# A change to a kernel

A Trainium2 kernel in raw Bass. Each change is traced through the code before it is run; then its result is given, and at the end why.

## The inputs

The reference program's inputs, by name, type and shape:

~~~text
L0_attn_x: float32 [8, 1024, 512]
L0_attn_w_project: float32 [1536, 512]
L0_attn_w_out: float32 [512, 512]
L0_ffn_gate_w: float32 [512, 64]
L0_ffn_bias: float32 [64]
L0_ffn_w_gate: float32 [64, 512, 192]
L0_ffn_w_up: float32 [64, 512, 192]
L0_ffn_w_down: float32 [64, 192, 512]
L0_ffn_ws_gate: float32 [512, 192]
L0_ffn_ws_up: float32 [512, 192]
L0_ffn_ws_down: float32 [192, 512]
~~~

## The kernel

This version passes the check below. Parts that the changes do not touch are left out, as marked.

~~~python
# ... lines 1 to 4 stand in the diff
F32 = mybir.dt.float32
F16 = mybir.dt.float16
BF16 = mybir.dt.bfloat16
U32 = mybir.dt.uint32
ALU = mybir.AluOpType
ACT = mybir.ActivationFunctionType
AX_X = mybir.AxisListType.X
S_X = 16.0
# ... lines 13 to 17 left out
M_HI = 4096.0
BIG = 1.0e30
NO_SLOT = 1.0e6
def sandwich_kernel(nc, x, w_qkv_t, w_out_t, gate_w, bias, w_gate, w_up, w_down, ws_gate, ws_up, ws_down, out):
    NB, SEQ, D = x.shape
    NT = SEQ // P
    C = D // P
    NH = 16
    DH = D // NH
    E = gate_w.shape[1]
    FF = w_gate.shape[2]
    FR = FF - P
    K = 6
    G, KG = 8, 4
    ROUTE_SCALE = 2.5
    CAP = 2 * (512 * K // E)
    TOK = NB * SEQ
# ... lines 35 to 40 left out
    HT = HALF // P
    SM_SCALE = float(DH) ** -0.5 / (S_QK * S_QK)
    LN_SP = 6.931471805599453
    GROUPS = []
    for half in range(2):
        for j in range(0, (half + 1) * HT, 2):
            GROUPS.append((half, [(jj, max(jj, half * HT)) for jj in (j, j + 1)]))
    NG = len(GROUPS)
    def group_blocks(g):
        half, blocks = GROUPS[g]
        res, col = [], 0
        for j, i0 in blocks:
            w = ((half + 1) * HT - i0) * P
            if col // 512 != (col + w - 1) // 512:
                col = (col + 511) // 512 * 512
            res.append((j, i0, w, col))
            col += w
        return res, col
# ... lines 59 to 61 left out
    slot_d = nc.dram_tensor("token_of_slot", (CAP * E, 1), U32, kind="Internal").ap()
    outf = out.rearrange("b s d -> (b s) d")
    xf = x.rearrange("b s d -> (b s) d")
    with ExitStack() as ctx:
        def sb(name, cols, dt=F32, parts=P):
            return ctx.enter_context(nc.sbuf_tensor(name, [parts, cols], dt))
        def sem(name):
            return ctx.enter_context(nc.semaphore(name))
        def view(region, off, cols, dt=F32):
            words = cols * (4 if dt in (F32, U32) else 2) // 4
            ap = region[:, off:off + words]
            return ap if dt == F32 else ap.bitcast(dt)
# ... lines 74 to 91 left out
        stack = sb("stack", NH * SEQ)
        stq = view(stack, 0, NH * SEQ, F16).rearrange("p (h s) -> p h s", h=NH)
        stk = view(stack, NH * SEQ // 2, NH * SEQ, F16).rearrange("p (h s) -> p h s", h=NH)
# ... lines 95 to 97 left out
        p32 = view(pt, 0, 3072).rearrange("p (n c) -> p n c", n=3)
        phl = view(pt, 3072, 3 * 2048, F16).rearrange("p (n l c) -> p n l c", n=3, l=2)
# ... lines 100 to 116 left out
        gex = view(pt, 2048, FF + E)
        grc = view(pt, 2304, FF)
        hid = view(pt, 2496, FF)
# ... lines 120 to 126 left out
        sc_t = sb("sc_t", NT * E)[:, :].rearrange("p (t e) -> p t e", t=NT)
# ... lines 128 to 135 left out
        gmask = sb("gmask", HT * G)
        gneg = sb("gneg", HT * G)
        wsum = sb("wsum", HT)[:, :].rearrange("p (t o) -> p t o", o=1)
        carry = sb("carry", E)
# ... lines 140 to 147 stand in the diff
        TO, TX, AO, FU, DN, TH = 0, 1, 2, 3, 6, 7
        def aux(n, cols=512):
            return bank(4 + n, cols)
        def o_bank(half):
            return bank(6 + half, HT * (2 * DH + 1)).rearrange("p (i c) -> p i c", i=HT)
        class Tiles:
            def __init__(self, first):
                self.first, self.n = first, 0
            def take(self, k=1):
                n = self.n
                self.n += k
                return self.first + n, n % 2
# ... lines 160 to 165 stand in the diff
        N_LOOP = N_S + 2 * N_QUAD + 2 * (N_S + 2) + 2 + 5 * 2
        N_SEQ = N_LOOP + N_OPEN + 4
        TURNS = NT + 2
        tiles_s = [("s", h, j) for h in range(LEAD) for j in range(N_S)]
        at_m = HPC * N_S
# ... lines 171 to 183 left out
        held = {e: sem(f"held_{e}") for e in ("sp", "pool", "dve", "pe")}
        def hold(name, eng, s, value):
            eng.wait_ge(s, value)
            eng.sem_inc(held[name], 1)
        s_const = sem("s_const")
        s_vconst = sem("s_vconst")
# ... lines 190 to 206 left out
        m_comb = sem("m_comb")
        m_hi = sem("m_hi")
        m_rows = sem("m_rows")
# ... lines 210 to 215 stand in the diff
        o_recip = sem("o_recip")
        o_summed = sem("o_summed")
        o_done = sem("o_done")
# ... lines 219 to 237 left out
        ff_exp = sem("ff_exp")
        h_step = sem("h_step")
# ... lines 240 to 249 left out
        wgt_ready = sem("wgt_ready")
        wgt_out = sem("wgt_out")
        slot_ready = sem("slot_ready")
        slot_copied = sem("slot_copied")
        tok_step = sem("tok_step")
        slot_put = sem("slot_put")
        R = 4
        U = 8
        AHEAD = R - 1
        wup = view(stack, 0, R * 2 * C * FF).rearrange("p (n k c f) -> p n k c f", n=R, k=2, c=C)
        wdo = view(stack, R * 2 * C * FF, R * 2 * D).rearrange("p (n k d) -> p n k d", n=R, k=2)
        xg = view(xt_reg, 0, R * XW).rearrange("p (n d) -> p n d", n=R)
        xgT = view(xt_reg, R * XW, 2 * C * CAP).rearrange("p (n c s) -> p n c s", n=2, c=C)
        exg = view(xt_reg, R * XW + 2 * C * CAP, 2 * CAP).rearrange("p (k s) -> p k s", k=2)
        exh = view(xt_reg, R * XW + 2 * C * CAP + 2 * CAP, 2 * 2 * CAP).rearrange("p (n k s) -> p n k s", n=2, k=2)
        oe = view(o_reg, 0, 2 * D).rearrange("p (n d) -> p n d", n=2)
# ... lines 266 to 296 left out
        f_rstd = sem("f_rstd")
        f_norm = sem("f_norm")
        f_sum = sem("f_sum")
        f_out = [sem(f"f_out{n}") for n in range(FS)]
        NF = TOK // (FT * P)
        def experts_sync(sp):
            sp.wait_ge(slot_put, (NB + 1) * 16 * NT * K)
            sp.dma_start(slots[0:CAP, :], slot_d.rearrange("(s e) o -> s (e o)", e=E)).then_inc(idx_in, 16)
            with sp.Fori(0, E // R) as e0_turn:
                e0 = e0_turn * R
                for n in range(R):
                    sp.wait_ge(eo_psum, e0 + n + 1)
                    ups = lambda w: w[bass.ds(e0 + n, 1), :, :].rearrange("o (p c) f -> (o p) c f", c=C)
                    sp.dma_start(wup[:, n, 0, :, :], ups(w_gate)).then_inc(w_in[n], 16)
                    sp.dma_start(wup[:, n, 1, :, :], ups(w_up)).then_inc(w_in[n], 16)
                    down = w_down[bass.ds(e0 + n, 1), :, :].rearrange("o f d -> (o f) d")
                    sp.dma_start(wdo[:, n, 0, :], down[0:P, :]).then_inc(w_in[n], 16)
                    sp.dma_start(wdo[0:FR, n, 1, :], down[P:FF, :]).then_inc(w_in[n], 16)
# ... lines 315 to 335 left out
        def experts_pool(pool):
            g = nc.gpsimd
            def gather(e, n):
                g.tensor_copy(slot_c[0:CAP, n:n + 1], slots[0:CAP, bass.ds(e, 1)]).then_inc(idx_c, 1)
                hold("pool", pool, idx_c, e + 1)
                g.indirect_dma_start(out=xg[0:CAP, n % R, :], out_offset=None, in_=xw_d,
                                     in_offset=bass.IndirectOffsetOnAxis(ap=slot_c[0:CAP, n:n + 1], axis=0),
                                     bounds_check=TOK + P - 1, oob_is_err=True).then_inc(xg_in[n % R], 16)
            def add(e, n, first=False):
                hold("pool", pool, oe_ready, e + 1)
                if not first:
                    hold("pool", pool, added, e * 16)
                    pool.sem_inc(oe_free, 1)
                g.indirect_dma_start(out=y_d, out_offset=bass.IndirectOffsetOnAxis(ap=slot_c[0:CAP, n:n + 1], axis=0),
                                     in_=oe[0:CAP, n % 2, :], in_offset=None, bounds_check=TOK + P - 1,
                                     oob_is_err=True, compute_op=ALU.add).then_inc(added, 16)
# ... lines 352 to 372 left out
            pool.sem_inc(all_added, 1)
            with pool.Fori(0, NF // FS) as i_turn:
                i = i_turn * FS
                for n in range(FS):
                    hold("pool", pool, f_var, i + n + 1)
                    g.tensor_scalar(f_ve[:, n, :], f_mv[:, n, :, 1], EPS, None, ALU.add).then_inc(f_eps, 1)
# ... lines 379 to 381 left out
                    g.tensor_tensor(f_ve[:, n, :], f_mv[:, n, :, 0], f_rs[:, n, :], ALU.mult).then_inc(f_mr, 1)
                    hold("pool", pool, f_mr, i + n + 1)
                    g.tensor_scalar(f_nm[:, n, :], f_ve[:, n, :], -1.0, None, ALU.mult).then_inc(f_rstd, 1)
        def experts_act(act):
# ... lines 386 to 396 left out
            with act.Fori(0, NF // FS) as i_turn:
                i = i_turn * FS
                for n in range(FS):
                    act.wait_ge(f_rstd, i + n + 1)
                    for t in range(FT):
                        ins = a.activation(fy[:, n, t, :], fy[:, n, t, :], ACT.Identity, bias=f_nm[:, n, t:t + 1],
                                           scale=f_rs[:, n, t:t + 1])
                    ins.then_inc(f_norm, 1)
        def experts_dve(dve):
            v = nc.vector
            dve.sem_inc(e_hid, 1)
            with dve.Fori(0, E // R) as e0_turn:
                e0 = e0_turn * R
                for n in range(R):
# ... lines 411 to 414 left out
                    for i, (j, kp) in enumerate(blocks):
                        v.tensor_scalar(exg[0:kp, j, :], exg[0:kp, j, :], 1.0, None, ALU.add).then_inc(e_step, 1)
                    for i, (j, kp) in enumerate(blocks):
                        dve.wait_ge(e_step, k + i + 1)
                        v.reciprocal(exg[0:kp, j, :], exg[0:kp, j, :]).then_inc(e_step, 1)
                    for i, (j, kp) in enumerate(blocks):
                        dve.wait_ge(e_step, k + i + 3)
                        v.tensor_tensor(exh[0:kp, m, j, :], bank(2 + m, CAP, j * CAP)[0:kp], exg[0:kp, j, :],
                                        ALU.mult).then_inc(e_step, 1)
                    for i, (j, kp) in enumerate(blocks):
                        dve.wait_ge(e_step, k + i + 5)
                        ins = v.tensor_tensor(exh[0:kp, m, j, :], bank(2 + m, CAP, (2 + j) * CAP)[0:kp],
                                              exh[0:kp, m, j, :], ALU.mult)
                    ins.then_inc(e_hid, 1)
                    weigh(dve, e0 + n, n)
            def stats(i, n):
                dve.wait_ge(f_in[n], i * (32 // FS) + 32)
                for t in range(FT):
                    ins = v.bn_stats(f_st[:, n, t, :], fy[:, n, t, :])
                ins.then_inc(f_stat, 1)
                hold("dve", dve, f_stat, i + n + 1)
                for t in range(FT):
                    ins = v.bn_aggr(f_mv[:, n, t, :], f_st[:, n, t, :])
                ins.then_inc(f_var, 1)
            def residual(i, n):
                dve.wait_ge(f_norm, i + n + 1)
                v.tensor_tensor(fy[:, n, :, :], fy[:, n, :, :], fx[:, n, :, :], ALU.add).then_inc(f_sum, 1)
# ... lines 442 to 455 left out
        def weigh(dve, e, n):
            dve.wait_ge(eo_psum, R + e + 1)
            dve.wait_ge(oe_free, e + 1)
            nc.vector.tensor_scalar(oe[0:CAP, n % 2, :], bank(4 + n % 2)[0:CAP], xg[0:CAP, n, bass.ds(D + e, 1)], None,
                                    ALU.mult).then_inc(oe_ready, 1)
        def experts_pe(pe):
            mm = nc.tensor.matmul
            pe.drain().then_inc(eo_psum, R)
            def turn(e, n, round_):
                pe.wait_ge(xg_in[n], round_)
                for c in range(C):
                    ins = nc.tensor.transpose(bank(n % 2, CAP, c * CAP), xg[0:CAP, n, c:D:C], ident[0:CAP, 0:CAP])
                ins.then_inc(xgt_psum, 1)
            def up(e, n, round_):
                pe.wait_ge(xgt_sb, e + 1)
                pe.wait_ge(w_in[n], round_)
                for k in range(2):
                    for j, kp in ((0, P), (1, FR)):
                        for c in range(C):
                            ins = mm(bank(2 + n % 2, CAP, (2 * k + j) * CAP)[0:kp], wup[:, n, k, c, j * P:j * P + kp],
                                     xgT[:, n % 2, c, :], start=c == 0, stop=c == C - 1)
                ins.then_inc(up_psum, 1)
# ... lines 478 to 489 left out
            with pe.Fori(0, (E - R) // R) as e0_turn:
# ... lines 491 to 493 left out
            for i in range(R - 2):
                steady(E - R + i, i, E - R)
            up(E - 1, R - 1, (E // R) * 64)
# ... lines 497 to 503 stand in the diff
        wff32 = view(stack, C * 4 * D, C * FW).rearrange("p (c o) -> p c o", c=C)
        wdn32 = view(stack, C * 4 * D + C * FW, 2 * D).rearrange("p (c o) -> p c o", c=2)
# ... lines 506 to 512 stand in the diff
            ln = (lambda t: t) if more else (lambda t: None)
            L = 2 if more else 0
            step(b, 0, tiles_at(b, 0), s=LEAD, sc=LEAD % HPC)
            with eng.Fori(0, 2) as q:
                t = tiles_at(b, q * N_QUAD + N_S)
                for r in range(HPC):
# ... lines 519 to 525 stand in the diff
            at += 2 * (N_S + L)
            step(b, 11, tiles_at(b, at), ln=ln(2), m=3)
            wait_rows(b, 3)
            with eng.Fori(0, 4) as q:
                step(b, q + 12, tiles_at(b, q * L + at + 2 + L), ln=ln(q + 3))
# ... lines 531 to 537 left out
        def _(sp):
# ... lines 539 to 547 left out
            def load_x(n):
                sp.wait_ge(xl_ready, n + 1)
                sp.dma_start(xl_in[:, :], xf[bass.ds(n * P, P), :]).then_inc(x_in, 16)
            def stack_up(b, g, k, n):
                sp.wait_ge(aux_free, n + 1)
                for r, part in enumerate(((0, 0, 1), (0, 1, 0))[k]):
                    for j in range(HPC):
                        sp.dma_start((stq, stk)[k][r * DH:(r + 1) * DH, bass.ds(g * HPC + j, 1), :],
                                     stg[j * DH:(j + 1) * DH, k, part:part + 1, :]).then_inc(stacked[k], 16)
            def rows_up(b, g, n):
                sp.wait_ge(aux_free, n + 2)
                for l in range(2):
                    dst = stq[3 * DH + l:3 * DH + l + 1, bass.ds(g * HPC, HPC), :]
                    sp.dma_start(dst.rearrange("o h (i q) -> o (h i) q", q=P), mrow[0:HPC * NT, l, :]).then_inc(m_rows, 16)
            sp.wait_ge(s_const, N_CONST)
# ... lines 563 to 575 stand in the diff
                for kind, *what in items:
                    if kind == "in order":
                        continue
                    n, _ = tiles.take(2 if kind in ("ln", "rows") else 1)
                    if kind == "a" and what[2] == 1:
                        stack_up(b, what[0], what[1], n)
                    if kind == "rows":
                        rows_up(b, 0, n)
            def after(b, post, more):
# ... lines 585 to 588 left out
                if post:
                    sp.wait_ge(pv_done, NG * (b * NH + NH))
# ... lines 591 to 624 left out
        def _(pool):
# ... lines 626 to 647 left out
            pool.wait_ge(s_vconst, 8)
            pool.wait_ge(s_init, 32)
            pool.sem_inc(o_done, 2)
            pool.sem_inc(xl_ready, 1)
            pool.sem_inc(slot_ready, 2)
            pool.sem_inc(oe_free, 2)
            def norm(stat, n, var, mean, r, eps, s_eps, s_pow, s_nrm):
                hold("pool", pool, stat, n + 1)
                g.tensor_scalar(r[:, 0:1], var, eps, None, ALU.add).then_inc(s_eps, 1)
# ... lines 657 to 659 left out
                g.tensor_scalar(r[:, 2:3], mean, r[:, 1:2], -1.0, ALU.mult, ALU.mult).then_inc(s_nrm, 1)
# ... lines 661 to 666 left out
            def attn_out(n, h, half):
                hold("pool", pool, o_copied, n + 1)
                g.tensor_tensor(osum[:, half, :, :], osb[:, half, :, 0:DH], osb[:, half, :, DH + 1:2 * DH + 1],
                                ALU.add).then_inc(o_summed, 1)
                pool.wait_ge(o_recip, n + 1)
# ... lines 672 to 688 stand in the diff
                    first_norm((b + 1) * NT + ln)
                if not (isinstance(h, int) and h == 0):
                    attn_out(2 * n - 1, h - 1, 1)
                attn_out(2 * n, h, 0)
                hold("pool", pool, slot_put, n * (8 * K) + 8 * K)
                if isinstance(h, int) and h == 0:
                    hold("pool", pool, slot_ready, b * 2 + 2)
            def count_before(b, hf):
                hold("pool", pool, sel_ready, b * 2 + hf + 1)
                for t in range(HT):
# ... lines 699 to 701 left out
                    g.tensor_tensor(carry[:, :], carry[:, :], sel[hf][:, t, :], ALU.add).then_inc(r_carry, 1)
                    hold("pool", pool, r_carry, n + 2)
            def sequence(b, more):
# ... lines 705 to 715 left out
                g.tensor_scalar(tok_f[:, :], tok_f[:, :], float(SEQ), None, ALU.add).then_inc(tok_step, 1)
                hold("pool", pool, tok_step, 2 * b + 1)
                g.tensor_copy(tok_i[:, :], tok_f[:, :]).then_inc(tok_step, 1)
                hold("pool", pool, tok_step, 2 * b + 2)
            for t in range(NT):
                first_norm(t)
            with pool.Fori(0, NB - 1) as b:
# ... lines 723 to 731 stand in the diff
            a_ = nc.scalar
            copy = lambda o, i, scale=1.0: a_.activation(o, i, ACT.Copy, scale=scale)
            act.wait_ge(s_wld, 16 * 8)
            for src, dst in SPLITS:
                copy(dst[:, 0], src, S_W).then_inc(s_whi, 1)
            act.wait_ge(s_vconst, V_CONST)
            def ln_apply(n):
                act.wait_ge(ln_nrm, n + 1)
                a_.activation(xl[:, :], xl_in[:, :], ACT.Identity, bias=lnr[:, 2:3], scale=lnr[:, 1:2]).then_inc(xl_ready, 1)
            def ln_hi(t, tiles):
                n, k = tiles.take(2)
                act.wait_ge(aux_full, n + 2)
                copy(xT[:, 0, :, bass.ds(t * P, P)], aux(k).rearrange("p (c s) -> p c s", c=C), S_X).then_inc(xt_hi, 1)
            def v_part(t, tiles):
                n, k = tiles.take()
                act.wait_ge(aux_full, n + 1)
                copy(vv[:, t, :, 0:DH], aux(k).rearrange("p (h d) -> p h d", h=NH), S_V / (S_X * S_W)).then_inc(v_hi, 1)
            def a_part(b, g, qk, half, tiles):
                n, k = tiles.take()
                act.wait_ge(aux_full, n + 1)
                if half == 0 and not (isinstance(b, int) and b == 0 and g == 0):
                    act.wait_ge(stacked[qk], (b * (NH // HPC) + g) * STK)
                copy(stg[:, qk, 0, half * HALF:(half + 1) * HALF], aux(k), S_QK / (S_X * S_W)).then_inc(a_hi, 1)
            def maxima(b, g, tiles):
                n, k = tiles.take(2)
                act.wait_ge(aux_full, n + 2)
                if not (isinstance(b, int) and b == 0 and isinstance(g, int) and g == 0):
                    act.wait_ge(m_rows, (b * (NH // HPC) + g) * 32)
                copy(mrow[0:HPC * NT, 0, :], aux(k, P)[0:HPC * NT], -1.0 / M_HI).then_inc(m_hi, 1)
            def exp(n, gi, w, fresh):
                act.wait_ge(st_psum, n + 1)
                if not (fresh and gi < 3):
                    act.wait_ge(pl_done, n - 2)
                a_.activation(p32[:, gi % 3, 0:w], bank(2 * (gi % 2), w), ACT.Exp, bias=ln_sp[:, 0:1],
                              scale=SM_SCALE).then_inc(exp_done, 1)
            def prob_hi(n, gi, w, fresh):
                act.wait_ge(exp_done, n + 1)
                if not (fresh and gi < 3):
                    act.wait_ge(pv_done, n - 2)
                copy(phl[:, gi % 3, 0, 0:w], p32[:, gi % 3, 0:w]).then_inc(ph_done, 1)
            def copy_out(b, h, half):
                n = 2 * (b * NH + h) + half
# ... lines 774 to 785 stand in the diff
                    if gi == 5:
# ... lines 787 to 794 stand in the diff
                        maxima(b, m, tiles)
                    if ln is not None and gi == 4:
                        ln_hi(ln, tiles)
            def beside(b, items, tiles):
                for kind, *what in items:
                    if kind == "ln":
# ... lines 801 to 809 left out
            def after(b, post, more):
# ... lines 811 to 817 left out
                for s in range(TURNS):
                    u, r = b * NT + s - 1, b * NT + s - 2
                    if post and 1 <= s < NT + 1:
# ... lines 821 to 823 left out
                        copy(x2T[:, (s - 1) % 2, 0, :], bank(TX), S_X).then_inc(x2_hi, 1)
                    if post and s < NT:
# ... lines 826 to 828 left out
                        copy(oT[:, s % 2, 0, :], bank(TO)).then_inc(ot_hi, 1)
                    if more:
                        beside(b + 1, BESIDE[s][0], tiles)
                    if post and s < NT:
# ... lines 833 to 837 left out
                        a_.activation(xn[:, s % 2, :], bank(AO), ACT.Identity, bias=nr2[:, c, 2:3],
                                      scale=nr2[:, c, 1:2]).then_inc(a_norm, 1)
                    if post and 1 <= s < NT + 1:
                        act.wait_ge(ff_psum, u + 1)
# ... lines 842 to 847 stand in the diff
                        act.wait_ge(p_nrm, b * (2 * NT) + k + 2)
                        a_.activation(xn[:, s % 2, :], x1[:, s % 2, :], ACT.Identity, bias=nr2[:, c + 1, 2:3],
                                      scale=nr2[:, c + 1, 1:2]).then_inc(xn2_ready, 1)
                    if post and s >= 2:
# ... lines 852 to 854 left out
                        copy(ysh[:, s % 2, :], bank(DN), 1.0 / (S_H * S_W)).then_inc(y_sb, 1)
                    if more:
                        beside(b + 1, BESIDE[s][2], tiles)
                    if post and 1 <= s < NT + 1:
# ... lines 859 to 861 left out
                        copy(hT[:, 0, 0, :], bank(TH, P), H_SCALE).then_inc(ht_hi, 1)
                        copy(hT[0:FR, 0, 1, :], bank(TH, P, P)[0:FR], H_SCALE).then_inc(ht_hi, 1)
# ... lines 864 to 883 left out
        def routing(dve, b, k):
            v = nc.vector
            def step(ins):
                k[0] += 1
                ins.then_inc(r_step, 1)
            def link(ins):
                step(ins)
                hold("dve", dve, r_step, b * RS + k[0])
# ... lines 892 to 923 left out
            def best_experts(hf):
# ... lines 925 to 933 left out
                v.tensor_tensor(wgt[hf], sc_t[:, hf * HT:(hf + 1) * HT, :], sel[hf], ALU.mult).then_inc(sel_ready, 1)
# ... lines 935 to 937 left out
                v.scalar_tensor_tensor(out=wgt[hf], in0=wgt[hf], scalar=ROUTE_SCALE, in1=wsum[:, :, :].to_broadcast((P, HT, E)),
                                       op0=ALU.mult, op1=ALU.mult).then_inc(wgt_ready, 1)
            def to_slots(hf, tiles):
# ... lines 941 to 944 left out
                v.scalar_tensor_tensor(out=neg[hf], in0=pos, scalar=-float(E),
                                       in1=slot_e[:, :].rearrange("p (o e) -> p o e", o=1).to_broadcast((P, HT, E)),
                                       op0=ALU.mult, op1=ALU.subtract).then_inc(aux_free, 2)
# ... lines 948 to 954 left out
                dve.wait_ge(slot_copied, b * (2 * NH) + 2 * NH)
                v.tensor_scalar(slot_i[:, hf * HT * K:(hf + 1) * HT * K].rearrange("p (t k) -> p t k", t=HT), top8[:, :, 0:K], -1.0, None,
                                ALU.mult).then_inc(slot_ready, 1)
            return best_groups, best_experts, to_slots
        @block.vector
        def _(dve):
            v = nc.vector
            vi = lambda i: i.then_inc(s_vconst, 1)
# ... lines 963 to 966 left out
            vi(v.memset(slot_i[:, :], int(NO_SLOT)))
            vi(v.memset(tok_i[:, :], 0))
            dve.wait_ge(s_const, N_CONST)
            vi(v.tensor_copy(slot_e[:, :], cols_i[:, :]))
            vi(v.tensor_scalar(tok_f[:, :], tok_c[:, :], -float(SEQ), None, ALU.add))
            for n, (src, dst) in enumerate(SPLITS):
                dve.wait_ge(s_whi, n + 1)
# ... lines 974 to 985 stand in the diff
                dve.wait_ge(x_in, n * 16 + 16)
                v.bn_stats(lst[:, :], xl_in[:, :]).then_inc(ln_st, 1)
                hold("dve", dve, ln_st, n + 1)
                v.bn_aggr(lmv[:, :], lst[:, :]).then_inc(ln_stat, 1)
            def ln_lo(n, t, tiles):
                _, k = tiles.take(2)
# ... lines 992 to 995 left out
            def v_part(n, t, tiles):
                _, k = tiles.take()
                dve.wait_ge(v_hi, n + 1)
                rest_of(vv[:, t, :, DH + 1:2 * DH + 1], aux(k).rearrange("p (h d) -> p h d", h=NH), S_V / (S_X * S_W),
                        vv[:, t, :, 0:DH]).then_inc(aux_free, 1)
            def a_part(b, g, qk, half, tiles):
                _, k = tiles.take()
                dve.wait_ge(a_hi, (b * NT + g * 2 + qk) * 2 + half + 1)
                cols = slice(half * HALF, (half + 1) * HALF)
                rest_of(stg[:, qk, 1, cols], aux(k), S_QK / (S_X * S_W), stg[:, qk, 0, cols]).then_inc(aux_free, 1)
# ... lines 1006 to 1011 left out
            def in_order(b, g, tiles):
# ... lines 1013 to 1015 left out
                v.tensor_tensor(mc[:, :, HT:NT], mx[:, :, 0, HT:NT], mx[:, :, 1, HT:NT], ALU.max).then_inc(m_comb, 1)
                dve.wait_ge(m_comb, b * (NH // HPC) + g + 1)
            def maxima(b, g, tiles):
                n, k = tiles.take(2)
                dve.wait_ge(m_hi, b * (NH // HPC) + g + 1)
                v.scalar_tensor_tensor(out=mrow[0:HPC * NT, 1, :], in0=mrow[0:HPC * NT, 0, :], scalar=M_HI,
                                       in1=aux(k, P)[0:HPC * NT], op0=ALU.mult, op1=ALU.add).then_inc(aux_free, 2)
            def prob_lo(n, gi):
                w = group_blocks(gi)[1]
# ... lines 1025 to 1035 stand in the diff
                for gi in range(NG):
# ... lines 1037 to 1043 stand in the diff
                    if gi == 3 and not fresh:
# ... lines 1045 to 1052 stand in the diff
                        maxima(b, m, tiles)
                    if ln is not None and gi == 4:
                        ln_lo((b + 1) * NT + ln, ln, tiles)
            def beside(b, items, tiles):
                for kind, *what in items:
                    if kind == "ln":
# ... lines 1059 to 1061 left out
                    elif kind == "a":
                        a_part(b, *what, tiles)
                    elif kind == "s":
                        s_max(what[0] % HPC, what[1], tiles)
                    elif kind == "in order":
                        in_order(b, 0, tiles)
                    elif kind == "rows":
                        maxima(b, 0, tiles)
            def after(b, post, more):
                tiles = tiles_after(b, more)
                if post:
                    n = NG * (b * NH + NH)
                    prob_lo(n - 2, NG - 2)
                    prob_lo(n - 1, NG - 1)
# ... lines 1076 to 1087 stand in the diff
                    if post and 1 <= s < NT + 1:
                        dve.wait_ge(x2_hi, u + 1)
                        rest_of(x2T[:, (s - 1) % 2, 1, :], bank(TX), S_X, x2T[:, (s - 1) % 2, 0, :]).then_inc(x2_lo, 1)
                    if post and s < NT:
                        dve.wait_ge(ot_hi, b * NT + s + 1)
                        v.tensor_tensor(oT[:, s % 2, 1, :], bank(TO), oT[:, s % 2, 0, :], ALU.subtract).then_inc(ot_lo, 1)
                    if more:
                        beside(b + 1, BESIDE[s][0], tiles)
                    if post and s < NT:
                        k, c = 2 * s, (2 * s) % 4
                        dve.wait_ge(a_psum, b * NT + s + 1)
                        v.bn_stats(st2[:, c, :], bank(AO)).then_inc(p_st, 1)
# ... lines 1100 to 1102 left out
                        dve.wait_ge(xres_in[s % 2], (b * (NT // 2) + s // 2) * 16 + 16)
                        v.tensor_tensor(x1[:, s % 2, :], x1[:, s % 2, :], xn[:, s % 2, :], ALU.add).then_inc(x1_ready, 1)
                        dve.wait_ge(x1_ready, b * NT + s + 1)
                        v.bn_stats(st2[:, c + 1, :], x1[:, s % 2, :]).then_inc(p_st, 1)
# ... lines 1107 to 1119 stand in the diff
                    if post and s == TURNS - 1:
                        best_experts(1)
                    if more:
                        beside(b + 1, BESIDE[s][2], tiles)
                    if post and 1 <= s < NT + 1:
                        dve.wait_ge(ht_hi, u * 2 + 2)
                        rest_of(hT[:, 1, 0, :], bank(TH, P), H_SCALE, hT[:, 0, 0, :]).then_inc(ht_lo, 1)
                        rest_of(hT[0:FR, 1, 1, :], bank(TH, P, P)[0:FR], H_SCALE, hT[0:FR, 0, 1, :]).then_inc(ht_lo, 1)
# ... lines 1128 to 1150 left out
        def _(pe):
            def mm(o, l, r, start, stop, **kw):
                return nc.tensor.matmul(o, l, r, start=start, stop=stop, **kw)
            def split3(o, lhs, rhs, parts=((0, P),) * C):
                k = 0
                for c in range(len(parts)):
                    for l, r in ((0, 0), (0, 1), (1, 0)):
                        ins = mm(o, lhs(l, c), rhs(r, c), k == 0, k == 3 * len(parts) - 1)
                        k += 1
                return ins
            def transposes(o, src):
                for c in range(C):
                    ins = nc.tensor.transpose(o[:, c * P:(c + 1) * P], src[:, c * P:(c + 1) * P], ident[:, :])
# ... lines 1164 to 1177 left out
            def a_part(g, qk, half, tiles):
                n, k = tiles.take()
                free_aux(n)
                split3(aux(k), lambda l, c: wqkv[:, l, c, bass.ds(g * P + qk * D, P)],
                       lambda l, c: xT[:, l, c, half * HALF:(half + 1) * HALF]).then_inc(aux_full, 1)
            def s_part(s, j, tiles):
# ... lines 1184 to 1188 left out
                ins = mm(aux(k, w), stq[0:3 * DH, s, i * P:(i + 1) * P], stk[0:3 * DH, s, c:c + w], True, True,
                         skip_group_check=True)
                if last:
                    ins = mm(aux(k)[:, w - P:w], ident_b[:, :], mask_qk[:, :], False, True, skip_group_check=True)
                ins.then_inc(aux_full, 1)
            def wait_stacks(b, g):
                for k in range(2):
                    pe.wait_ge(stacked[k], (b * (NH // HPC) + g + 1) * STK)
            def maxima(b, g, tiles):
                n, k = tiles.take(2)
                pe.wait_ge(m_comb, b * (NH // HPC) + g + 1)
# ... lines 1200 to 1203 left out
            def scores_t(b, h, gi, fresh):
                n = NG * (b * NH + h) + gi
                if not (fresh and gi < 2):
                    pe.wait_ge(exp_done, n - 1)
                blocks, _ = group_blocks(gi)
                base = 2 * (gi % 2) * 512
                for j, i0, w, col in blocks:
                    ins = mm(PS[:, base + col:base + col + w], stk[:, h, j * P:(j + 1) * P],
                             stq[:, h, i0 * P:i0 * P + w], col % 512 == 0, True, skip_group_check=True)
                    if j == i0:
                        ins = mm(PS[:, base + col:base + col + P], ident_b[:, :], mask_kq[:, :], False, True,
                                 skip_group_check=True)
                ins.then_inc(st_psum, 1)
            def values(b, h, gi, fresh=False):
                half = GROUPS[gi][0]
                blocks, _ = group_blocks(gi)
                pe.wait_ge(pl_done, NG * (b * NH + h) + gi + 1)
                first = gi == 0 or GROUPS[gi - 1][0] != half
                if first and not fresh:
                    pe.wait_ge(o_copied, 2 * (b * NH + h) - 1 + half)
                ob = o_bank(half)
                for j, i0, w, col in blocks:
                    for q in range(w // P):
                        for l in range(2):
                            ins = mm(ob[:, i0 + q - half * HT, :], phl[:, gi % 3, l, col + q * P:col + (q + 1) * P],
# ... lines 1229 to 1235 stand in the diff
                for gi in range(NG):
                    scores_t(b, h, gi, fresh)
                    if s is not None:
                        s_part(s, 2 * gi, tiles)
                    if gi >= 3:
                        values(b, h, gi - 3, fresh)
                    elif not fresh:
# ... lines 1243 to 1250 stand in the diff
                        ln_turn((b + 1) * NT + ln, tiles)
            def beside(b, items, tiles):
                for kind, *what in items:
                    if kind == "ln":
                        ln_turn(b * NT + NT - 1, tiles)
                    elif kind == "v":
# ... lines 1257 to 1265 left out
            def after(b, post, more):
                tiles = tiles_after(b, more)
                if post:
                    for gi in range(3, NG):
                        values(b, NH - 1, gi)
                    pe.wait_ge(o_done, 2 * (b * NH + NH) + 2)
                for s in range(TURNS):
                    u, r = b * NT + s - 1, b * NT + s - 2
                    if post and 1 <= s < NT + 1:
# ... lines 1275 to 1277 left out
                        transposes(bank(TX), xn[:, (s - 1) % 2, :]).then_inc(tx_psum, 1)
                    if post and s < NT:
                        if s >= 1:
                            pe.wait_ge(ot_lo, b * NT + s)
                        transposes(bank(TO), o_sb[:, s, :]).then_inc(to_psum, 1)
# ... lines 1283 to 1307 left out
                    if post and 1 <= s < NT + 1:
# ... lines 1309 to 1312 left out
                        nc.tensor.transpose(bank(TH, P, P)[0:FR], hid[:, P:FF], ident[:, :]).then_inc(th_psum, 1)
# ... lines 1314 to 1325 left out
            pe.wait_ge(s_vconst, V_CONST)
# ... lines 1327 to 1360 left out
~~~

## The check

Each version is built for the chip and then run in the instruction-level simulator with its race detector on. The run must end, and the outputs must be finite and agree with the reference within bounds. A version can fail by a data race, a semaphore race, a deadlock, NaN or inf, wrong values, a read of memory that it has not written, or a refusal by the build. The simulator fills memory that was never written with NaN and refuses most reads of bytes that still belong to an earlier tile.

## Change 1, to the kernel above

~~~diff
--- before.py
+++ after.py
@@ -1,4 +1,5 @@
 from contextlib import ExitStack
+import numpy as np
 import concourse.bass as bass
 from concourse import mybir
 P = 128
@@ -140,8 +141,8 @@
         slot_i = sb("slot_i", NT * K, U32)
         tok_f = sb("tok_f", NT * K)
         tok_i = sb("tok_i", NT * K, U32)
-        slot_3 = sb("slot_3", K // 2, U32)
-        tok_3 = sb("tok_3", K // 2, U32)
+        slot_3 = sb("slot_3", K, U32)
+        tok_3 = sb("tok_3", K, U32)
         PS = ctx.enter_context(nc.psum_tensor("PS", [P, 8 * 512], F32))
         def bank(n, cols=512, first=0):
             return PS[:, n * 512 + first:n * 512 + first + cols]
@@ -160,6 +161,7 @@
         LEAD = HPC + 1
         S_TILES = [(i, c) for i in range(NT) for c in range(0, (i + 1) * P, 512)]
         N_S = len(S_TILES)
+        HI_BY_DVE = (2, 3)
         PRO = 2 * (NT - 1)
         N_OPEN = 2 + NT + 8 + LEAD * N_S + 2
         N_QUAD = HPC * N_S + 4 + 2
@@ -210,6 +212,7 @@
         st_psum = sem("st_psum")
         exp_done = sem("exp_done")
         ph_done = sem("ph_done")
+        ph_dve = sem("ph_dve")
         pl_done = sem("pl_done")
         pv_done = sem("pv_done")
         o_copied = sem("o_copied")
@@ -497,7 +500,7 @@
             down(E - 2, R - 2)
             down(E - 1, R - 1)
         N_CONST = 16
-        V_CONST = 12
+        V_CONST = 11
         block = ctx.enter_context(nc.Block())
         w32 = view(stack, 0, C * 3 * D).rearrange("p (c o) -> p c o", c=C)
         wo32 = view(stack, C * 3 * D, C * D).rearrange("p (c o) -> p c o", c=C)
@@ -506,7 +509,6 @@
         SPLITS = [(w32, wqkv), (wo32, wo), (wff32, wff), (wdn32[:, 0, :], wdn[:, :, 0, :]),
                   (wdn32[0:FR, 1, :], wdn[0:FR, :, 1, :])]
         STK = 16 * 3 * HPC
-        HS = 4 * NT
         RS = 90
         H_SCALE = S_H / (S_X * S_W) ** 2
         def loop_over_heads(eng, b, step, wait_rows, more):
@@ -519,7 +521,7 @@
                     if r == HPC - 1:
                         wait_rows(b, q + 1)
                     step(b, q * HPC + 1 + r, t, s=q * HPC + 1 + r + LEAD, sc=(1 + r + LEAD) % HPC,
-                         a=(q + 2, r) if r < 2 else None, m=q + 1 if r == 2 else None)
+                         a=[{1: (q + 2, 0, 0), 3: (q + 2, 0, 1), 5: (q + 2, 1, 0)}, {0: (q + 2, 1, 1)}, {}, {}][r], m=q + 1 if r == 2 else None)
             at = N_S + 2 * N_QUAD
             with eng.Fori(0, 2) as q:
                 step(b, q + 9, tiles_at(b, q * (N_S + L) + at), s=q + 9 + LEAD, sc=q + 2, ln=ln(q))
@@ -563,13 +565,15 @@
             sp.dma_start(xw_d[TOK:TOK + P, :], zeros_row).then_inc(s_init, 16)
             sp.dma_start(y_d[TOK:TOK + P, :], zeros_row[:, 0:D]).then_inc(wgt_out, 16)
             sp.dma_start(slot_d.rearrange("(s e) o -> s (e o)", e=E), slot_init[0:CAP, :]).then_inc(s_init, 16)
-            def step(b, h, tiles, s=None, sc=None, a=None, ln=None, m=None):
+            def step(b, h, tiles, s=None, sc=None, a={}, ln=None, m=None):
                 if ln is not None:
                     load_x((b + 1) * NT + ln)
                 n = tiles.first + tiles.n
-                tiles.take((N_S if s is not None else 0) + (2 if a or m is not None else 0) + (2 if ln is not None else 0))
-                if a:
-                    stack_up(b, a[0], a[1], n + 9)
+                tiles.take((N_S if s is not None else 0) + len(a) + (2 if m is not None else 0) + (2 if ln is not None else 0))
+                for k, gi in enumerate(a):
+                    g, qk, half = a[gi]
+                    if half == 1:
+                        stack_up(b, g, qk, n + 2 * (gi + 1) + k)
                 if m is not None:
                     rows_up(b, m, n + 6 if s is not None else n)
             def beside(b, items, tiles):
@@ -672,17 +676,17 @@
                 hold("pool", pool, o_summed, n + 1)
                 g.tensor_tensor(o_sb[:, half * HT:(half + 1) * HT, bass.ds(h * DH, DH)], osum[:, half, :, :],
                                 orec[:, half, :, :].to_broadcast((P, HT, DH)), ALU.mult).then_inc(o_done, 1)
-            def put_slots(n, c):
+            def put_slots(n, c, p=0):
                 k = K // 2
-                g.tensor_copy(slot_3[:, :], slot_i[:, bass.ds(c, k)]).then_inc(slot_copied, 1)
-                g.tensor_copy(tok_3[:, :], tok_i[:, bass.ds(c, k)]).then_inc(slot_copied, 1)
+                g.tensor_copy(slot_3[:, p * k:(p + 1) * k], slot_i[:, bass.ds(c, k)]).then_inc(slot_copied, 1)
+                g.tensor_copy(tok_3[:, p * k:(p + 1) * k], tok_i[:, bass.ds(c, k)]).then_inc(slot_copied, 1)
                 hold("pool", pool, slot_copied, 2 * n + 2)
                 for j in range(k):
                     g.indirect_dma_start(
-                        out=slot_d, out_offset=bass.IndirectOffsetOnAxis(ap=slot_3[:, j:j + 1], axis=0),
-                        in_=tok_3[:, j:j + 1], in_offset=None, bounds_check=CAP * E - 1,
+                        out=slot_d, out_offset=bass.IndirectOffsetOnAxis(ap=slot_3[:, p * k + j:p * k + j + 1], axis=0),
+                        in_=tok_3[:, p * k + j:p * k + j + 1], in_offset=None, bounds_check=CAP * E - 1,
                         oob_is_err=False).then_inc(slot_put, 16)
-            def step(b, h, tiles, s=None, sc=None, a=None, ln=None, m=None):
+            def step(b, h, tiles, s=None, sc=None, a={}, ln=None, m=None):
                 n = b * NH + h
                 put_slots(n, h * (K // 2))
                 if ln is not None:
@@ -723,9 +727,11 @@
                 sequence(b, True)
             sequence(NB - 1, False)
             hold("pool", pool, slot_ready, NB * 2 + 2)
-            with pool.Fori(0, NH) as h:
-                put_slots(h + NB * NH, h * (K // 2))
-                hold("pool", pool, slot_put, (h + NB * NH) * (8 * K) + 8 * K)
+            with pool.Fori(0, NH // 2) as h2:
+                for p in range(2):
+                    n = h2 * 2 + p + NB * NH
+                    hold("pool", pool, slot_put, n * (8 * K) - 8 * K)
+                    put_slots(n, h2 * K + p * (K // 2), p)
             experts_pool(pool)
         @block.scalar
         def _(act):
@@ -774,12 +780,14 @@
                 act.wait_ge(pv_done, NG * (b * NH + h) + (NG if half else 2))
                 act.wait_ge(o_done, n + 1)
                 copy(osb[:, half, :, 0:2 * DH + 1], o_bank(half)).then_inc(o_copied, 1)
-            def step(b, h, tiles, s=None, sc=None, a=None, ln=None, m=None):
+            def step(b, h, tiles, s=None, sc=None, a={}, ln=None, m=None):
                 fresh = isinstance(h, int) and h == 0
                 for gi in range(NG):
                     n = NG * (b * NH + h) + gi
                     exp(n, gi, group_blocks(gi)[1], fresh)
-                    if not (fresh and gi == 0):
+                    if s is None and gi - 1 in HI_BY_DVE:
+                        act.sem_inc(ph_done, 1)
+                    elif not (fresh and gi == 0):
                         prob_hi(n - 1, (gi - 1) % NG, group_blocks((gi - 1) % NG)[1], fresh and gi > 0)
                     if gi == 3 and not fresh:
                         copy_out(b, h - 1, 1)
@@ -787,8 +795,8 @@
                         copy_out(b, h, 0)
                     if s is not None:
                         tiles.take(2)
-                    if a and gi in (1, 3):
-                        a_part(b, a[0], a[1], (gi - 1) // 2, tiles)
+                    if gi in a:
+                        a_part(b, *a[gi], tiles)
                     if ln is not None and gi == 2:
                         ln_apply((b + 1) * NT + ln)
                     if m is not None and gi == 2:
@@ -842,6 +850,11 @@
                         if s >= 2:
                             act.wait_ge(h_ready, u)
                         a_.activation(gex, bank(FU, FF + E), ACT.Exp, scale=-1.0 / (S_X * S_W)).then_inc(ff_exp, 1)
+                        act.wait_ge(ff_exp, u * 4 + 1)
+                        a_.activation(gex, gex, ACT.Ln, bias=1.0).then_inc(ff_exp, 1)
+                        act.wait_ge(ff_exp, u * 4 + 2)
+                        a_.activation(grc, gex[:, 0:FF], ACT.Exp, scale=-1.0).then_inc(ff_exp, 1)
+                        a_.activation(sc_t[:, s - 1, :], gex[:, FF:FF + E], ACT.Exp, scale=-1.0).then_inc(ff_exp, 1)
                     if more:
                         beside(b + 1, BESIDE[s][1], tiles)
                     if post and s < NT:
@@ -974,12 +987,12 @@
                 v.scalar_tensor_tensor(out=dst[:, 1], in0=src, scalar=S_W, in1=dst[:, 0], op0=ALU.mult,
                                        op1=ALU.subtract).then_inc(s_wlo, 1)
             dve.wait_ge(s_wlo, len(SPLITS))
-            vi(v.memset(stq[3 * DH:P, :, :], 0.0))
-            vi(v.memset(stk[3 * DH:P, :, :], 0.0))
+            vi(v.memset(stack[3 * DH:P, :], 0.0))
+            word = lambda value: float(np.array([value, value], np.float16).view(np.float32)[0])
+            dve.wait_ge(s_vconst, 9)
+            vi(v.memset(stack[3 * DH:3 * DH + 2, NH * SEQ // 2:NH * SEQ], word(-1.0)))
             dve.wait_ge(s_vconst, 10)
-            vi(v.memset(stk[3 * DH:3 * DH + 2, :, :], -1.0))
-            dve.wait_ge(s_vconst, 11)
-            vi(v.memset(stk[3 * DH:3 * DH + 1, :, :], M_HI))
+            vi(v.memset(stack[3 * DH:3 * DH + 1, NH * SEQ // 2:NH * SEQ], word(M_HI)))
             def rest_of(out, psum, scale, hi):
                 return v.scalar_tensor_tensor(out=out, in0=psum, scalar=scale, in1=hi, op0=ALU.mult, op1=ALU.subtract)
             def ln_stats(n):
@@ -1025,11 +1038,19 @@
                 dve.wait_ge(ph_done, n + 1)
                 v.tensor_tensor(phl[:, gi % 3, 1, 0:w], p32[:, gi % 3, 0:w], phl[:, gi % 3, 0, 0:w],
                                 ALU.subtract).then_inc(pl_done, 1)
+            def prob_both(n, gi, k):
+                w = group_blocks(gi)[1]
+                dve.wait_ge(exp_done, n + 1)
+                dve.wait_ge(pv_done, n - 2)
+                v.tensor_copy(phl[:, gi % 3, 0, 0:w], p32[:, gi % 3, 0:w]).then_inc(ph_dve, 1)
+                dve.wait_ge(ph_dve, k + 1)
+                v.tensor_tensor(phl[:, gi % 3, 1, 0:w], p32[:, gi % 3, 0:w], phl[:, gi % 3, 0, 0:w],
+                                ALU.subtract).then_inc(pl_done, 1)
             def recip(b, h, half):
                 n = 2 * (b * NH + h) + half
                 dve.wait_ge(o_copied, n + 1)
                 v.reciprocal(orec[:, half, :, :], osb[:, half, :, DH:DH + 1]).then_inc(o_recip, 1)
-            def step(b, h, tiles, s=None, sc=None, a=None, ln=None, m=None):
+            def step(b, h, tiles, s=None, sc=None, a={}, ln=None, m=None):
                 fresh = isinstance(h, int) and h == 0
                 if m is not None:
                     in_order(b, m, tiles)
@@ -1037,7 +1058,10 @@
                     n = NG * (b * NH + h) + gi
                     if s is not None:
                         s_max(sc, 2 * gi, tiles)
-                    if not (fresh and gi < 2):
+                    if s is None and gi - 2 in HI_BY_DVE:
+                        k = len(HI_BY_DVE) * (b * (LEAD) + (h - (NH - LEAD))) + HI_BY_DVE.index(gi - 2)
+                        prob_both(n - 2, gi - 2, k)
+                    elif not (fresh and gi < 2):
                         prob_lo(n - 2, (gi - 2) % NG)
                     if s is not None:
                         s_max(sc, 2 * gi + 1, tiles)
@@ -1045,8 +1069,8 @@
                         recip(b, h - 1, 1)
                     if gi == 5:
                         recip(b, h, 0)
-                    if a and gi in (1, 3):
-                        a_part(b, a[0], a[1], (gi - 1) // 2, tiles)
+                    if gi in a:
+                        a_part(b, *a[gi], tiles)
                     if ln is not None and gi == 1:
                         ln_stats((b + 1) * NT + ln)
                     if m is not None and gi == 2:
@@ -1076,12 +1100,6 @@
                     recip(b, NH - 1, 1)
                 if more:
                     ln_stats((b + 1) * NT + NT - 1)
-                steps = [0]
-                def link(ins, wait=True):
-                    steps[0] += 1
-                    ins.then_inc(h_step, 1)
-                    if wait:
-                        dve.wait_ge(h_step, b * HS + steps[0])
                 best_groups, best_experts, to_slots = routing(dve, b, r_steps := [0])
                 for s in range(TURNS):
                     u = b * NT + s - 1
@@ -1107,13 +1125,11 @@
                         hold("dve", dve, p_st, b * (2 * NT) + k + 2)
                         v.bn_aggr(mv2[:, c + 1, :], st2[:, c + 1, :]).then_inc(p_stat, 1)
                     if post and 1 <= s < NT + 1:
-                        dve.wait_ge(ff_exp, u + 1)
-                        link(v.tensor_scalar(gex, gex, 1.0, None, ALU.add))
-                        link(v.reciprocal(sc_t[:, s - 1, :], gex[:, FF:FF + E]), False)
-                        link(v.reciprocal(grc, gex[:, 0:FF]))
+                        dve.wait_ge(ff_exp, u * 4 + 4)
                         if s >= 2:
                             dve.wait_ge(th_psum, u)
-                        link(v.tensor_tensor(hid, bank(FU, FF), grc, ALU.mult))
+                        v.tensor_tensor(hid, bank(FU, FF), grc, ALU.mult).then_inc(h_step, 1)
+                        dve.wait_ge(h_step, u + 1)
                         v.tensor_tensor(hid, bank(FU, FF, FF + E), hid, ALU.mult).then_inc(h_ready, 1)
                     if more:
                         beside(b + 1, BESIDE[s][1], tiles)
@@ -1229,7 +1245,7 @@
                                      vv[:, j, h, 0:2 * DH + 1], first and j == blocks[0][0] and q == 0 and l == 0, True,
                                      skip_group_check=True)
                 ins.then_inc(pv_done, 1)
-            def step(b, h, tiles, s=None, sc=None, a=None, ln=None, m=None):
+            def step(b, h, tiles, s=None, sc=None, a={}, ln=None, m=None):
                 fresh = isinstance(h, int) and h == 0
                 if m is not None and s is not None:
                     wait_stacks(b, m + 1)
@@ -1243,8 +1259,8 @@
                         values(b, h - 1, gi + 3)
                     if s is not None:
                         s_part(s, 2 * gi + 1, tiles)
-                    if a and gi in (1, 3):
-                        a_part(a[0], a[1], (gi - 1) // 2, tiles)
+                    if gi in a:
+                        a_part(*a[gi], tiles)
                     if m is not None and gi == 2:
                         maxima(b, m, tiles)
                     if ln is not None and gi == 4:
~~~

### Trace

1. Hunks in order.
- `import numpy as np`; `slot_3`, `tok_3` widen from 3 to 6 words.
- `HI_BY_DVE = (2, 3)` and semaphore `ph_dve` are new.
- `V_CONST` 12 to 11; `HS` goes.
- `a=` becomes a dict {gi: (g, qk, half)} in the head loop and in all five engines' `step`.
- SP: `stack_up` fires for half 1 at a computed tile index.
- Pool: `put_slots` gets `p`; the tail loop holds `slot_put` one put late.
- ACT: `act.sem_inc(ph_done, 1)` replaces `prob_hi` for two groups; three more activations after the gate Exp.
- DVE: float-word memsets, `prob_both`, and the add and reciprocals removed, with `h_step` recounted.
- PE: `gi in a`.

2. Constants. The indices agree with DH = 32, D = 512, NT = 8, K = 6, E = 64, FF = 192, HPC = 4. `S_TILES` gives 1+1+1+1+2+2+2+2 = 12, and NG = 2+4 = 6, so two s-tiles belong to each gi.

3. Memsets. One memset of `stack[3 * DH:P, :]` replaces two that covered the fp16 halves; stq is words 0 to 8191 and stk words 8192 to 16383, so the bytes match. The vconst count was 12 with two zero memsets and is 11 with one. The -1 memset waits for 9 and the M_HI memset waits for 10, so each overlapping write has its own completed predecessor. `word(-1.0)` is 0xBC00BC00 and `word(M_HI)` 0x6C006C00, both normal fp32 values, so two fp16 copies land per word. Nothing wrong here.

4. Dict `a`. For r=0 the tiles are at gi 1, 3, 5; for r=1 at gi 0. That is 3+1 = 4 per quad, which `N_QUAD = HPC * N_S + 4 + 2` expects. SP for r=0, gi=3, k=1 passes n+8+1 = n+9 and waits for `aux_free` n+10: eight s-tiles (gi 0 to 3), the gi-1 tile and the gi-3 tile make ten. For r=1, gi=0, k=0 it passes n+2 and waits for n+3: two s-tiles plus one. Both are exact. DVE's `a_hi` index (b*NT+g*2+qk)*2+half keeps its order: (0,0), (0,1), (1,0), (1,1). The half-0 wait on `stacked[qk]` is for the full previous count. This closes.

5. Gate chain. `gex` is pt 2048 to 2303, `grc` 2304 to 2495 and `hid` from 2496, so they are disjoint. ACT: Exp, wait 4u+1, Ln in place, wait 4u+2, then two Exp. DVE waits for 4u+4, the whole issued total. The next Exp waits for `h_ready` u, which follows DVE's read of `grc`. 1/(1+e^z) = exp(-ln(1+e^z)), so the algebra holds. `h_step` u+1 comes from one increment per u. Ln error adds a little; the skill page "ScalarE: Activation LUTs" gives exp errors up to 165 ULP, which is small unless a near tie in routing flips. The check bounds are not shown.

6. `prob_both`. Steps with s None are h = 11 to 15, five per batch, which is LEAD. k for b=0, h=11 is 0 and 1; h=12 gives 2 and 3; h=15 gives 8 and 9; b=1, h=11 gives 10. `ph_dve` is incremented only there, so k+1 is exact. The hi buffer is freed by `pv_done` n-2, as for ACT. Reading p32 and writing fp16 SBUF is legal on VectorE.

7. The bare increment. Does `act.sem_inc(ph_done, 1)` stand for a completed hi part of every earlier item? Take a step with h = 11 and m = NG*(b*NH+11). ACT's stream:
- gi=1: exp(m+1), prob_hi(m).
- gi=2: exp(m+2), prob_hi(m+1) with `.then_inc(ph_done, 1)` attached.
- gi=3: exp(m+3), then `act.sem_inc(ph_done, 1)` for item m+2.
- gi=4: exp(m+4), another bare increment for m+3.
- gi=5: prob_hi(m+4).
At gi=3, DVE has gi-2 = 1, which is not in `HI_BY_DVE`, so it runs prob_lo(m+1) behind `dve.wait_ge(ph_done, n + 1)` with n = m+1, hence value m+2. Before item m+1 is done the count stands at m+1. It can become m+2 through prob_hi(m+1)'s own increment or through the bare one.

8. Does anything order the bare increment behind prob_hi(m+1)? Between them on ACT stand exp(m+3)'s waits. `st_psum` m+4 comes from scores_t, which waited for `exp_done` m+2, that is exp(m+1). `pl_done` m+1 means prob_lo(m) finished. Neither includes prob_hi(m+1). At gi=3 `copy_out(b, h - 1, 1)` stands after the increment. The Trainium skill, page "PSUM — Partial Sum Buffer", says a sequencer-only instruction waits only for prior instructions to be dispatched, so an increment on one is no completion signal. Engine order on ACT does not help, since the increment is not an engine instruction. So ACT's sequencer may raise `ph_done` to m+2 while prob_hi(m+1) still writes `phl[:, 1, 0]`, and DVE then subtracts a half-written hi part.

9. Comparison with some other increments: `pool.sem_inc(oe_free, 1)` follows a hold on `added`, and experts_pe uses `pe.drain().then_inc`. The ACT one has no such predecessor. The suspicion holds: the wait for m+2 can be met by different increments, and the data access behind it is unordered too.

10. Tail of Pool. Each put issues three DMAs, 48 in all = 8*K. Let n0 = NB*NH.
- n0: waits for (n0-1)*48, already met.
- n0+1: waits for n0*48, already met by the hold in the steps.
- n0+2, p=0: waits for (n0+1)*48 with puts n0 and n0+1 both possibly in flight, 96 increments outstanding, and 48 of any mixture suffices.
Then `g.tensor_copy(slot_3[:, 0:3], ...)` rewrites indices that a DMA of put n0 may still read. The skill's DMA page warns of exactly this: two DMAs in flight sharing one semaphore, where later engines' completions fill the count. Elsewhere the code gives each slot its own semaphore, as `xg_in[n % R]`. This is a second fault of the same kind, met after all batches. SP's final wait (NB+1)*768 is the full total and remains right.

11. Weighing. Two places let a wait be met by different increments: `ph_done` at head 11 of the first attention batch, and `slot_put` at the Pool tail. The first is met far earlier. The underlying effect would be a data race on `phl` or `slot_3`, but the ambiguous wait is the more direct report. Values, space and deadlock checks gave nothing. The forecast is a semaphore race at `ph_done`, with a data race next in likelihood.

Verdict before the run: it fails with a semaphore race (chance of passing: 12 in 100).

### Result

The version failed with a semaphore race.

~~~text
SemaphoreRace: Activation (I-4120) increments semaphore 129:ph_done from 74 to 75 and is not ordered after DVE (I-6512)'s wait for it >= 74, which can be met by Activation (I-4106) (incremented it to 74) and also by this update: on hardware the wait may pass after either.
~~~

## Trying a fix

Steps 7 and 8 found this: the update from 74 to 75 is head 12's bare increment for item 74, and DVE waits for `prob_hi(73)`. The increment must follow count 74. Step 10's mixed `slot_put` count needs separate semaphores for puts in flight.

~~~diff
--- before.py
+++ after.py
@@ -257,4 +257,5 @@
         tok_step = sem("tok_step")
         slot_put = sem("slot_put")
+        slot_odd = sem("slot_odd")
         R = 4
         U = 8
@@ -304,5 +305,6 @@
         NF = TOK // (FT * P)
         def experts_sync(sp):
-            sp.wait_ge(slot_put, (NB + 1) * 16 * NT * K)
+            sp.wait_ge(slot_put, (2 * NB + 1) * 8 * NT * K)
+            sp.wait_ge(slot_odd, 8 * NT * K)
             sp.dma_start(slots[0:CAP, :], slot_d.rearrange("(s e) o -> s (e o)", e=E)).then_inc(idx_in, 16)
             with sp.Fori(0, E // R) as e0_turn:
@@ -677,5 +679,5 @@
                 g.tensor_tensor(o_sb[:, half * HT:(half + 1) * HT, bass.ds(h * DH, DH)], osum[:, half, :, :],
                                 orec[:, half, :, :].to_broadcast((P, HT, DH)), ALU.mult).then_inc(o_done, 1)
-            def put_slots(n, c, p=0):
+            def put_slots(n, c, p=0, done=slot_put):
                 k = K // 2
                 g.tensor_copy(slot_3[:, p * k:(p + 1) * k], slot_i[:, bass.ds(c, k)]).then_inc(slot_copied, 1)
@@ -686,5 +688,5 @@
                         out=slot_d, out_offset=bass.IndirectOffsetOnAxis(ap=slot_3[:, p * k + j:p * k + j + 1], axis=0),
                         in_=tok_3[:, p * k + j:p * k + j + 1], in_offset=None, bounds_check=CAP * E - 1,
-                        oob_is_err=False).then_inc(slot_put, 16)
+                        oob_is_err=False).then_inc(done, 16)
             def step(b, h, tiles, s=None, sc=None, a={}, ln=None, m=None):
                 n = b * NH + h
@@ -729,8 +731,8 @@
             hold("pool", pool, slot_ready, NB * 2 + 2)
             with pool.Fori(0, NH // 2) as h2:
-                for p in range(2):
+                for p, done in enumerate((slot_put, slot_odd)):
                     n = h2 * 2 + p + NB * NH
-                    hold("pool", pool, slot_put, n * (8 * K) - 8 * K)
-                    put_slots(n, h2 * K + p * (K // 2), p)
+                    hold("pool", pool, done, h2 * (8 * K) + (1 - p) * NB * NH * (8 * K))
+                    put_slots(n, h2 * K + p * (K // 2), p, done)
             experts_pool(pool)
         @block.scalar
@@ -787,4 +789,5 @@
                     exp(n, gi, group_blocks(gi)[1], fresh)
                     if s is None and gi - 1 in HI_BY_DVE:
+                        act.wait_ge(ph_done, n - 1)
                         act.sem_inc(ph_done, 1)
                     elif not (fresh and gi == 0):
~~~

At gi 3 the new wait asks for n - 1, exactly the items before the bare increment, so nothing later can meet DVE's wait early. In the tail each half has its own count: eight puts of 48 give 384, and SP waits for both totals. The risks are one more semaphore, a left-out wait on `slot_put`, and the accuracy or ordering of the new gate chain. None has a printed line against it. Chance of passing: 80 in 100.

The patched version passed the check.

The run confirms that both edits pass together; neither was tested alone, and the patched version was not run on a chip. The patch cures both faults: the one at `ph_done` is the one reported, and the one at `slot_put` rests on step 10's reading, since no run printed it. At gi 3 ACT now waits for its previous copy, so its sequencer gives up running ahead there; at gi 4 its own bare increment already meets the wait. Two puts may still be in flight. Left-out waits on `slot_put` stay unseen. No further place shows.

## Why change 1 failed

The rule that decides the case is on the skill page "PSUM — Partial Sum Buffer": a sequencer-only instruction waits for dispatch of earlier work, not for its completion. In the passing kernel each `ph_done` update here was attached to a `prob_hi` copy, and ScalarE's queue is strict FIFO, so a later copy could not stand in for an earlier one. By the page's rule a chip could be harmed too: DVE may subtract a `phl` part still being written. That is not run.

The trace in hindsight. The forecast was right. Steps 7 to 9 decided it: the bare ACT increment beside `prob_lo`'s wait. Step 7's list for h = 11 is incomplete at "gi=2: exp(m+2), prob_hi(m+1)": `maxima` with m = 3 follows there, and DVE waits for its `m_hi` before `prob_lo(m+1)`, which likely orders that head. Step 8 is false for h = 11 on the same ground: the waits and the copy of `maxima` also stand between `prob_hi(m+1)` and the bare increment, and the `m_hi` wait keeps DVE from subtracting a half-written part there. Step 11, "`ph_done` at head 11", is therefore false: value 74 is head 12, where the conclusion of step 8 holds. Its list of waits leaves out `ln_apply`, which also stands at gi 2 when `ln` is given; that wait on `ln_nrm` goes back to `ln_stats` at gi 1 and does not include `prob_hi(m+1)`. Step 10's second fault is real by the DMA page but was not reached in the failing run. The patched version removes it as well: `slot_odd` counts the odd puts of the tail, and each wait takes the full total that its own semaphore has been given so far. The pass also settles the accuracy doubt in step 5 for this check.

To carry over. When an engine's copy is moved elsewhere and a bare semaphore increment keeps the count, check whether that increment can run before the engine's previous copy completes, and whether it is ordered after the wait that it could meet too early. If neither order holds, wait for that copy first, order the increment after that wait, or recount the waits. Test each head's extra waits, since some instances may be ordered by them.
